# A change to a kernel

A Trainium2 kernel in raw Bass. Each change is traced through the code before it is run; then its result is given, and at the end why.

## The inputs

From the reference program:

~~~python
kernel_name = 'mk_xattn_seq_d1_seqx_r8_1d617c'
~~~

The reference program's inputs, by name, type and shape:

~~~text
x: float32 [64, 64, 256]
ctx_2048: float32 [64, 64, 256]
L0_xattn_ln1_w: float32 [256]
L0_xattn_ln1_b: float32 [256]
L0_xattn_ln2_w: float32 [256]
L0_xattn_ln2_b: float32 [256]
L0_xattn_maa_x: float32 [256]
L0_xattn_maa_w1: float32 [256, 160]
L0_xattn_maa_w2: float32 [5, 32, 256]
L0_xattn_maa_stack: float32 [5, 256]
L0_xattn_time_decay: float32 [256]
L0_xattn_decay_w1: float32 [256, 64]
L0_xattn_decay_w2: float32 [64, 256]
L0_xattn_faaaa: float32 [32, 8]
L0_xattn_Wr: float32 [256, 256]
L0_xattn_Wk: float32 [256, 256]
L0_xattn_Wv: float32 [256, 256]
L0_xattn_Wg: float32 [256, 256]
L0_xattn_Wo: float32 [256, 256]
L0_xattn_gn_w: float32 [256]
L0_xattn_gn_b: float32 [256]
L0_xattn_ffn_maa_k: float32 [256]
L0_xattn_ffn_maa_r: float32 [256]
L0_xattn_ffn_Wk: float32 [256, 256]
L0_xattn_ffn_Wr: float32 [256, 256]
L0_xattn_ffn_Wv: float32 [256, 256]
~~~

## The kernel

This version passes the check below. Parts that the changes do not touch are left out, as marked.

~~~python
from contextlib import ExitStack
import concourse.bass as bass
from concourse import mybir
F32 = mybir.dt.float32
ALU = mybir.AluOpType
ACT = mybir.ActivationFunctionType
B, L, E, H = 64, 64, 256, 32
S = E // H
LORA, DECAY = 32, 64
EPS = 1e-5
LN_EXP = "natural_log_exp_and_others"
ROOT = 16
assert ROOT * ROOT == E
P = 128
FOLD, DFOLD = P // LORA, P // DECAY
HF = E // P
SEQS = [4, 6, 8, 8, 8, 8, 8, 8, 6]
FIRST = [sum(SEQS[:c]) for c in range(len(SEQS))]
NCH = len(SEQS)
NB = 8
T = NB * L
TT = T // P
assert sum(SEQS) == B and all(2 <= n <= NB and n * L % P == 0 for n in SEQS)
G4 = P // H
JH = S // G4
NQ = JH * HF
SUBS = 3
DVE_STEPS = """
    st1.0 nrm1.0 shift.0 cwv.0 cs0.0 mix0.0 mix3.0 mix2.0 mix1.0 a0.0 a1.0 sc0.0 rk.0 mix4.0 shift.1 sc1.0 rs0.0
    bonus.0 mix0.1 mix1.1 rs1.0 a2.0 mix2.1 sc2.0 mix3.1 rs2.0 mix4.1 a3.0 sc3.0 rk.1 rs3.0 bonus.1 shift.2 a0.1
    sc0.1 mix0.2 mix1.2 gate.0 rs0.1 mix2.2 a1.1 a2.1 sc1.1 mix3.2 rs1.1 shift2.0 mix4.2 a3.1 sc2.1 sc3.1 rs2.1
    rk.2 rs3.1 out.0 shift.3 bonus.2 a0.2 sc0.2 gate.1 mix0.3 mix1.3 rs0.2 mix2.3 a1.2 mix3.3 sc1.2 a2.2
    shift2.1 rs1.2 mix4.3 sc2.2 a3.2 rs2.2 sc3.2 rs3.2 rk.3 out.1 a0.3 shift.4 bonus.3 sc0.3 gate.2 mix0.4
    mix1.4 rs0.3 mix2.4 a1.3 mix3.4 sc1.3 rs1.3 a2.3 shift2.2 mix4.4 sc2.3 rs2.3 a3.3 sc3.3 rk.4 rs3.3 out.2
    a0.4 bonus.4 shift.5 sc0.4 gate.3 mix0.5 mix1.5 a1.4 mix2.5 rs0.4 mix3.5 sc1.4 rs1.4 a2.4 shift2.3 mix4.5
    a3.4 sc2.4 sc3.4 rs2.4 rk.5 rs3.4 out.3 a0.5 shift.6 bonus.5 sc0.5 gate.4 mix0.6 mix1.6 rs0.5 mix2.6 a1.5
    mix3.6 sc1.5 a2.5 rs1.5 shift2.4 mix4.6 sc2.5 rs2.5 a3.5 sc3.5 rk.6 rs3.5 a0.6 out.4 shift.7 bonus.6 sc0.6
    gate.5 mix0.7 mix1.7 rs0.6 mix2.7 a1.6 sc1.6 mix3.7 rs1.6 a2.6 shift2.5 a3.6 mix4.7 sc2.6 sc3.6 rs2.6 rs3.6
    rk.7 out.5 shift.8 a0.7 bonus.7 sc0.7 gate.6 mix0.8 mix1.8 rs0.7 a1.7 mix2.8 sc1.7 mix3.8 rs1.7 a2.7
    shift2.6 mix4.8 a3.7 sc2.7 sc3.7 rs2.7 rs3.7 out.6 a0.8 rk.8 sc0.8 a1.8 gate.7 rs0.8 bonus.8 sc1.8 rs1.8
    a2.8 sc2.8 rs2.8 shift2.7 a3.8 sc3.8 rs3.8 gate.8 gate.9 out.7 gate.10 st2.8 st2.9 nrm2.8 st2.10 nrm2.9
    shift2.8 nrm2.10 shift2.9 shift2.10 out.8 out.9 out.10
"""
PE_STEPS = """
    T1.0 W1.0 X01.0 X2.0 X3.0 P0.0 D1.0 P1.0 VS.0 D2.0 T1.1 P3.0 X4.0 CB.0 P4.0 W1.1 X01.1 BO.0 S0.0 P0.1 X2.1
    P1.1 X3.1 S1.0 D1.1 X4.1 P3.1 D2.1 T1.2 S2.0 CB.1 S3.0 P4.1 VR.0 W1.2 X01.2 WI.0 X2.2 WO.0 BO.1 S0.1 P0.2
    X3.2 T2.0 P1.2 X4.2 S1.1 RR.0 D1.2 KK.0 P3.2 D2.2 T1.3 Y2.0 S2.1 S3.1 CB.2 VR.1 P4.2 W1.3 WI.1 X01.3 WO.1
    X2.3 BO.2 S0.2 X3.3 P0.3 X4.3 T2.1 P1.3 D1.3 RR.1 S1.2 P3.3 KK.1 T1.4 D2.3 Y2.1 S2.2 S3.2 CB.3 VR.2 P4.3
    W1.4 WI.2 X01.4 WO.2 X2.4 BO.3 S0.3 X3.4 P0.4 X4.4 T2.2 P1.4 S1.3 RR.2 D1.4 KK.2 P3.4 D2.4 Y2.2 S2.3 T1.5
    S3.3 CB.4 VR.3 P4.4 W1.5 WI.3 X01.5 WO.3 X2.5 BO.4 X3.5 P0.5 S0.4 X4.5 T2.3 S1.4 P1.5 RR.3 D1.5 KK.3 P3.5
    D2.5 Y2.3 T1.6 S2.4 S3.4 CB.5 VR.4 P4.5 W1.6 WI.4 X01.6 WO.4 X2.6 BO.5 S0.5 X3.6 P0.6 T2.4 X4.6 P1.6 S1.5
    RR.4 D1.6 KK.4 D2.6 P3.6 Y2.4 S2.5 T1.7 S3.5 CB.6 VR.5 P4.6 W1.7 WI.5 X01.7 WO.5 X2.7 BO.6 S0.6 X3.7 P0.7
    T2.5 P1.7 X4.7 S1.6 D1.7 RR.5 P3.7 KK.5 D2.7 T1.8 Y2.5 S2.6 S3.6 CB.7 VR.6 P4.7 W1.8 WI.6 X01.8 WO.6 BO.7
    X2.8 S0.7 P0.8 X3.8 T2.6 X4.8 P1.8 S1.7 RR.6 D1.8 D2.8 KK.6 P3.8 Y2.6 S2.7 S3.7 VR.7 CB.8 WI.7 P4.8 WO.7
    BO.8 S0.8 T2.7 S1.8 S2.8 RR.7 KK.7 S3.8 VR.8 Y2.7 WO.8 WO.9 WO.10 T2.8 T2.9 RR.8 T2.10 RR.9 KK.8 RR.10 KK.9
    KK.10 Y2.8 Y2.9 Y2.10
"""
ACT_STEPS = """
    xn.0 st.0 th.0 st.1 thd.0 nrm.0 v.0 k.0 nrm.1 w.0 xn.1 r.0 tg.0 th.1 st.2 v.1 k.1 nrm.2 thd.1 r.1 w.1 xn.2
    sq.0 tg.1 th.2 rstd.0 st.3 st2.0 nrm2.0 v.2 xn2.0 k.2 rr.0 thd.2 nrm.3 r.2 kk.0 xn.3 w.2 sq.1 rstd.1 tg.2
    th.3 st.4 st2.1 nrm2.1 v.3 xn2.1 k.3 thd.3 rr.1 nrm.4 r.3 kk.1 w.3 xn.4 sq.2 rstd.2 tg.3 th.4 st.5 st2.2 v.4
    nrm2.2 xn2.2 k.4 rr.2 nrm.5 thd.4 kk.2 r.4 w.4 xn.5 sq.3 rstd.3 tg.4 th.5 st.6 st2.3 nrm2.3 v.5 xn2.3 k.5
    nrm.6 rr.3 thd.5 kk.3 r.5 w.5 xn.6 sq.4 rstd.4 tg.5 th.6 st.7 st2.4 nrm2.4 v.6 xn2.4 k.6 nrm.7 rr.4 thd.6
    kk.4 w.6 r.6 xn.7 sq.5 rstd.5 tg.6 th.7 st2.5 nrm2.5 v.7 xn2.5 k.7 st.8 thd.7 rr.5 r.7 nrm.8 kk.5 xn.8 w.7
    sq.6 rstd.6 tg.7 th.8 st2.6 nrm2.6 xn2.6 v.8 k.8 thd.8 nrm2.8 rr.6 w.8 kk.6 r.8 sq.7 rstd.7 tg.8 st2.7
    nrm2.7 xn2.7 rr.7 sq.8 kk.7 rstd.8 st2.8 st2.9 st2.10 xn2.8 xn2.9 xn2.10 rr.8 rr.9 rr.10 kk.8 kk.9 kk.10
"""
POOL_STEPS = """
    rd1.0 ad0.0 ad3.0 s00.0 rd1.1 ad0.1 s01.0 rd1.2 ad1.0 s02.0 s03.0 s00.1 s01.1 ad0.2 ad1.1 ad1.2 rd2.0 ad3.1
    rd1.3 ad4.0 ad3.2 ad4.1 s02.1 ad4.2 s03.1 s00.2 s01.2 ad0.3 ad1.3 ay.0 rd1.4 rd2.1 ad3.3 s02.2 ad4.3 s03.2
    s00.3 ad0.4 ay.1 ad1.4 s01.3 rd2.2 s02.3 ad3.4 rd1.5 s03.3 ad4.4 s00.4 s01.4 ad0.5 ad1.5 rd2.3 ad3.5 rd1.6
    ay.2 s02.4 s03.4 ad4.5 ay.3 s00.5 s01.5 ad0.6 ad1.6 rd2.4 ad3.6 s02.5 rd1.7 ad4.6 s03.5 s00.6 ad0.7 s01.6
    ad1.7 ay.4 s02.6 rd2.5 ad3.7 rd1.8 ad4.7 s03.6 s00.7 s01.7 ad0.8 ay.5 ad1.8 s02.7 rd2.6 ad3.8 s03.7 ad4.8
    s00.8 s01.8 s02.8 rd2.7 ay.6 s03.8 ay.7 ay.8 rd2.8 rd2.9 rd2.10
"""
SP_STEPS = """
    lx.0 lx.1 vst.0 lx.2 vl1.0 vl0.0 lx.3 vst.1 lx.4 vl0.1 vl1.1 lr.0 sx2.0 vst.2 vl0.2 lr.1 vl1.2 vst.3 sx2.1
    lx.5 lr.2 vl0.3 vl1.3 vst.4 lx.6 sx2.2 lr.3 vl0.4 vl1.4 vst.5 lx.7 sx2.3 vl0.5 lr.4 vl1.5 vst.6 vl0.6 lx.8
    sx2.4 lr.5 vl1.6 sx2.5 lr.6 vst.7 vl0.7 vl1.7 vst.8 sx2.6 lr.7 vl0.8 vl1.8 sx2.7 lr.8 sx2.8
"""
WARM = {("KK", 1): 6, ("RR", 7): 5, ("RR", 9): 1, ("T1", 0): 2, ("T2", 2): 6, ("T2", 3): 6, ("T2", 4): 6,
        ("T2", 5): 6, ("T2", 6): 6, ("T2", 7): 14, ("T2", 9): 3, ("W1", 0): 1, ("WO", 0): 6, ("WO", 8): 6,
        ("X01", 0): 2}
ADDED = (0, 1, 3, 4)
MIXED = {0: 1, 1: 2, 2: 3, 3: 4, 4: 5}
FILL = 2
BY_DMA = (0, 1, 3, 4)
VECS = ["ln1_w", "ln1_b", "ln2_w", "ln2_b", "maa_x", "maa0", "maa1", "maa2", "maa3", "maa4",
        "time_decay", "u", "gn_w", "gn_b", "ffn_k", "ffn_r"]
COL = {name: HF * n for n, name in enumerate(VECS)}
MIX_K, MIX_W, MIX_V, MIX_R, MIX_G = range(5)
MIXES = [MIX_V, MIX_K, MIX_W, MIX_R, MIX_G]
LARGE = ["Wv", "Wk", "Wr", "Wg", "Wo", "Fr", "Fk", "Fv"]
def extent(c):
    return SEQS[c], SEQS[c] * L, SEQS[c] * L // P
LAST = NCH - 1
PARTS = LAST + SUBS
def part(k):
    if k < LAST:
        return k, 0, extent(k)[1]
    n = extent(LAST)[1] // SUBS
    return LAST, (k - LAST) * n, n
def schedule(text):
    return [(name, int(c)) for name, c in (step.split(".") for step in text.split())]
def build(nc, x, prev, s0, vecs, w1, w2, dw1, dw2, large, consts, rows_in, out):
    vscr = nc.dram_tensor("v_scratch", [2, E * T], F32, kind="Internal").ap()
    with ExitStack() as ctx:
        def sb(name, shape):
            return ctx.enter_context(nc.sbuf_tensor(name, shape, F32))
        def sem(name):
            return ctx.enter_context(nc.semaphore(name))
# ... lines 112 to 129 left out
        var1 = sb("var1", [P, TT])
        rs1 = sb("rs1", [P, TT])
        sh1 = sb("sh1", [P, TT])
        xhat = sb("xhat", [P, TT, E])
        xn = sb("xn", [P, 2, HF, T])
        sx = sb("sx", [P, HF, T])
        mix = sb("mix", [P, HF, T])
        th = sb("th", [P, 2, T])
        x5 = sb("x5", [P, 4, HF, T])
        v_sb = sb("v_sb", [P, JH, T])
        k_sb = sb("k_sb", [P, 2, HF, T])
        r_sb = sb("r_sb", [P, 2, HF, T])
        w_sb = sb("w_sb", [P, 2, HF, NB, L])
        thd = sb("thd", [P, T // DFOLD])
        sg = sb("sg", [P, 2, JH, T])
        bonus = sb("bonus", [P, 2, JH, T])
        vrep = sb("vrep", [P, HF, S * T])
        kv = sb("kv", [P, 2, G4, NB, L])
        att = sb("att", [P, JH, T])
        sq = sb("sq", [P, JH, T])
        rstd = sb("rstd", [P, T])
        xres = sb("xres", [P, TT, E])
        mean2 = sb("mean2", [P, TT])
        bn = sb("bn", [P, max(SUBS, extent(0)[2]), 8])
        var2 = sb("var2", [P, TT])
        rs2 = sb("rs2", [P, TT])
        sh2 = sb("sh2", [P, TT])
        xn2 = sb("xn2", [P, HF, T])
        xk = sb("xk", [P, HF, T])
        xr = sb("xr", [P, HF, T])
        trr = sb("trr", [P, TT, E])
        ob = sb("ob", [P, TT, E])
        pa = ctx.enter_context(nc.psum_tensor("pa", [P, 2, T], F32))
        pb = ctx.enter_context(nc.psum_tensor("pb", [P, 2, T], F32))
        pc = ctx.enter_context(nc.psum_tensor("pc", [P, 2, T], F32))
        patt = ctx.enter_context(nc.psum_tensor("patt", [P, JH, T], F32))
        in_const, in_vec, in_prev, in_w1, in_w2, in_dw, in_s0 = [
            sem(n) for n in ("in_const", "in_vec", "in_prev", "in_w1", "in_w2", "in_dw", "in_s0")]
        in_vk, in_rg, in_late = [sem(n) for n in ("in_vk", "in_rg", "in_late")]
        LARGE_PARTS = [(["Wv", "Wk"], in_vk), (["Wr", "Wg"], in_rg), (["Wo", "Fv"], in_late)]
        x_in = [sem("x_in0"), sem("x_in1")]
        res_in, v_stored, v_in, out_stored = sem("res_in"), sem("v_stored"), sem("v_in"), sem("out_stored")
        inited, s0_put = sem("inited"), sem("s0_put")
        scale1_ready, shift1_ready, scale2_ready, shift2_ready = [sem(n) for n in ("scale1_ready", "shift1_ready", "scale2_ready", "shift2_ready")]
        mean1_ready, var1_ready, xhat_ready, sx_ready, mix_ready = [sem(n) for n in ("mean1_ready", "var1_ready", "xhat_ready", "sx_ready", "mix_ready")]
        mixed, rk_ready, bonus_ready, sg_ready = [sem(n) for n in ("mixed", "rk_ready", "bonus_ready", "sg_ready")]
        mixed_first = [sem(f"mixed_first{n}") for n in range(len(MIXES))]
        x5_ready = {n: sem(f"x5_ready{n}") for n in ADDED}
        x5_added = {n: sem(f"x5_added{n}") for n in ADDED}
        kv_ready, state_ready, rs_ready = [sem(n) for n in ("kv_ready", "state_ready", "rs_ready")]
        bonus_put, scaled, y_ready, x2_ready = [sem(n) for n in ("bonus_put", "scaled", "y_ready", "x2_ready")]
        mean2_ready, var2_ready, xhat2_ready, sx2_ready, xk_ready, xr_ready = [sem(n) for n in ("mean2_ready", "var2_ready", "xhat2_ready", "sx2_ready", "xk_ready", "xr_ready")]
        gated, out_ready, u_put, fv_put, ln_put = [sem(n) for n in ("gated", "out_ready", "u_put", "fv_put", "ln_put")]
        bn_done, bn_summed, moments_ready = [sem(n) for n in ("bn_done", "bn_summed", "moments_ready")]
        bn_done1, bn_summed1, in_spread, spread = [sem(n) for n in ("bn_done1", "bn_summed1", "in_spread", "spread")]
        wv_summed, wv_centered, s0_summed, s0_centered = [sem(n) for n in ("wv_summed", "wv_centered", "s0_summed", "s0_centered")]
        x2_stored, y_added, squared1, squared2 = [sem(n) for n in ("x2_stored", "y_added", "squared1", "squared2")]
        xn_ready, th_ready, v_ready, k_ready, thd_ready, r_ready = [sem(n) for n in ("xn_ready", "th_ready", "v_ready", "k_ready", "thd_ready", "r_ready")]
        e_ready, w_ready, sq_ready, ln_ready, rstd_ready = [sem(n) for n in ("e_ready", "w_ready", "sq_ready", "ln_ready", "rstd_ready")]
        xn2_ready, trr_ready, relu_ready, kk_ready = [sem(n) for n in ("xn2_ready", "trr_ready", "relu_ready", "kk_ready")]
        t1_done, w1_done, x_done, pv_done, pk_done, d1_done, pr_done, d2_done, pg_done, cb_done = [
            sem(n) for n in ("t1_done", "w1_done", "x_done", "pv_done", "pk_done", "d1_done", "pr_done", "d2_done", "pg_done", "cb_done")]
        summed, var_done, wo_done, t2_done, rr_done, kk_done, y2_done = [
            sem(n) for n in ("summed", "var_done", "wo_done", "t2_done", "rr_done", "kk_done", "y2_done")]
        kk_buf, xhat2, sx2, e_buf = sq, ob, sq, mix
        to_rows = att[:, :, 0:P]
        def vec(name, half):
            return vec_sb[:, COL[name] + half:COL[name] + half + 1]
        def weight(name, kt):
            return large_sb[:, LARGE.index(name), kt, :]
        def whole(name):
            return large_sb[:, LARGE.index(name)].rearrange("p a e -> p (a e)")
        def by_seq(ap):
            return ap.rearrange("p (b t) -> p b t", t=L)
        v_in_half = [v_in, sem("v_in1")]
        def x5_slot(n):
            return n % 4
        def wait_mixed(engine, c, n):
            if c == 0:
                engine.wait_ge(mixed_first[n], 1)
            else:
                engine.wait_ge(mixed, 5 * (c - 1) + MIXED[n])
        def mixed_by(c, n):
            return mixed_first[n] if c == 0 else mixed
        def acc(c, first, later):
            return first if c == 0 else later
        def shifted(c):
            return xr if c == 0 else sx
        def rk(c):
            return xk if c == 0 else th
        def dma_adds(c, n):
            return c >= FILL and n in BY_DMA
        def wait_x5(engine, c, n):
            if dma_adds(c, n):
                engine.wait_ge(x5_added[n], 16 * (c + 1 - FILL))
            else:
                engine.wait_ge(x5_ready[n], min(c + 1, FILL) if n in BY_DMA else c + 1)
        def ends(k):
            return min(k, LAST)
        def tiles(k):
            _, at, n = part(k)
            return range(at // P, (at + n) // P)
        def span(k):
            _, at, n = part(k)
            return slice(at, at + n)
        def tile_span(k):
            return slice(tiles(k)[0], tiles(k)[-1] + 1)
        def product(k):
            return pc if k < LAST else (pa, pb, pc)[k - LAST]
        def product_tok(k):
            return product(k)[:, :, :].rearrange("p a (t e) -> p (a t) e", e=E)
        def squares(c):
            return mix if c == LAST else sq
        def tokens(dram, c):
            n = extent(c)[1]
            return dram[FIRST[c] * L:FIRST[c] * L + n, :].rearrange("(t p) e -> p t e", p=P)
        block = ctx.enter_context(nc.Block())
        @block.sync
        def _(sp):
            def scratch(c, p):
                n = extent(c)[1]
                return vscr[p, 0:E * n].rearrange("(h d t) -> h d t", h=H, d=S)
            def load_x(c, p):
                if c >= 2:
                    sp.wait_ge(xhat_ready, c - 1)
                sp.dma_start(x_tok[:, p, 0:extent(c)[2]], tokens(x, c)).then_inc(x_in[p], 16)
            def load_large(names, done):
                lo, hi = LARGE.index(names[0]), LARGE.index(names[-1]) + 1
                sp.dma_start(large_sb[:, lo:hi, :, :], large[:, lo:hi]).then_inc(done, 16)
            def load_next(c, p):
                if c >= 2:
                    load_x(c, p)
            def store_v(c, p):
                sp.wait_ge(v_ready, c + 1)
                for j in range(JH):
                    sp.dma_start(scratch(c, p)[:, G4 * j:G4 * (j + 1), :].rearrange("h d t -> d h t"),
                                 v_sb[:, j, 0:extent(c)[1]]).then_inc(v_stored, 16)
            def load_v(c, p, half):
                sp.wait_ge(v_stored, 16 * JH * (c + 1))
                if c >= 1:
                    sp.wait_ge(kv_ready, NQ * (c - 1) + (NQ - 1 if half == 0 else NQ))
                heads = H // HF
                n = extent(c)[1]
                src = scratch(c, p).rearrange("h d t -> h (d t)")[half * heads:(half + 1) * heads]
                src = src.unsqueeze(1).broadcast_to([heads, S, S * n])
                sp.dma_start(vrep[:, half, 0:S * n], src).then_inc(v_in_half[half], 16)
            def load_res(c, p):
                if c >= 1:
                    sp.wait_ge(x2_stored, 16 * c)
                    sp.wait_ge(xhat2_ready, c)
                sp.dma_start(xres[:, 0:extent(c)[2], :], tokens(x, c)).then_inc(res_in, 16)
            def store_x2(c, p):
                if c < LAST:
                    sp.wait_ge(x2_ready, c + 1)
                    sp.dma_start(tokens(out, c), xres[:, 0:extent(c)[2], :]).then_inc(x2_stored, 16)
                    return
                for k in range(LAST, PARTS):
                    sp.wait_ge(out_ready, k - LAST + 1)
                    sp.dma_start(tokens(out, c)[:, tile_span(k), :], ob[:, tile_span(k), :]).then_inc(out_stored, 16)
            load_x(0, 0)
            sp.dma_start(const_sb[:, :], consts).then_inc(in_const, 16)
# ... lines 291 to 294 left out
            sp.dma_start(w24_sb[:, :, :], w2[:, 1:]).then_inc(in_w2, 16)
            for names, done in LARGE_PARTS[0:2]:
                load_large(names, done)
            sp.dma_start(dw1_sb[:, :, :], dw1).then_inc(in_dw, 16)
            sp.dma_start(dw2_sb[:, :, :], dw2).then_inc(in_dw, 16)
            sp.dma_start(to_rows, rows_in).then_inc(in_spread, 16)
            load_x(1, 1)
            sp.dma_start(s0_sb[:, :, :, :], s0).then_inc(in_s0, 16)
            for names, done in LARGE_PARTS[2:]:
                load_large(names, done)
            stages = {
                "lx": load_next, "vst": store_v, "vl0": lambda c, p: load_v(c, p, 0), "vl1": lambda c, p: load_v(c, p, 1),
                "lr": load_res, "sx2": store_x2}
            for name, c in schedule(SP_STEPS):
                stages[name](c, c % 2)
            sp.wait_ge(x2_stored, 16 * (NCH - 1))
            sp.wait_ge(y_added, 16 * (NCH - 1))
            sp.wait_ge(out_stored, 16 * SUBS)
            sp.wait_ge(v_stored, 16 * JH * NCH)
        @block.gpsimd
        def _(pool):
            pool.memset(w_sb[:, :, :, :, 0:1], 0.0).then_inc(inited, 1)
            pool.memset(eps_sb[:, :], EPS).then_inc(inited, 1)
            pool.memset(eps_row[:, :], E * EPS).then_inc(inited, 1)
            pool.memset(neg_half[:, :], -0.5).then_inc(inited, 1)
            pool.wait_ge(inited, 4)
            def add_xn(c, n):
                if not dma_adds(c, n):
                    return
                wait_mixed(pool, c, n)
                nt = extent(c)[1]
                pool.dma_start(x5[:, x5_slot(n), :, 0:nt], xn[:, c % 2, :, 0:nt], accum_op=ALU.add).then_inc(x5_added[n], 16)
            def scale1(c):
                pool.wait_ge(var1_ready, c + 1)
                if c >= 1:
                    pool.wait_ge(xhat_ready, c)
                n = extent(c)[2]
                pool.tensor_tensor(rs1[:, 0:n], var1[:, 0:n], neg_half[:, 0:n], ALU.pow).then_inc(scale1_ready, 1)
            def scale2(k):
                if k < LAST:
                    pool.wait_ge(var2_ready, k + 1)
                else:
                    pool.wait_ge(moments_ready, k - LAST + 1)
                if k >= 1:
                    pool.wait_ge(xhat2_ready, ends(k))
                t = tile_span(k)
                pool.tensor_tensor(rs2[:, t], var2[:, t], neg_half[:, t], ALU.pow).then_inc(scale2_ready, 1)
            def put_s0(c, q):
                j, half = divmod(q, HF)
                if c > 0 or q >= 2:
                    pool.wait_ge(summed, NQ * c + q - 1)
                if c == 0:
                    pool.wait_ge(s0_centered, HF)
                nb = extent(c)[0]
                pool.tensor_copy(kv[:, q % 2, :, 0:nb, 0],
                                 s0_sb[:, half, G4 * j:G4 * (j + 1), FIRST[c]:FIRST[c] + nb]).then_inc(s0_put, 1)
            def add_y(c):
                if c == LAST:
                    return
                pool.wait_ge(gated, c + 1)
                pool.wait_ge(x2_stored, 16 * (c + 1))
                pool.dma_start(tokens(out, c), trr[:, 0:extent(c)[2], :], accum_op=ALU.add).then_inc(y_added, 16)
            stages = {
                "ay": add_y, **{f"ad{n}": (lambda c, n=n: add_xn(c, n)) for n in ADDED},
                "rd1": scale1, "rd2": scale2,
                **{f"s0{q}": (lambda c, q=q: put_s0(c, q)) for q in range(NQ)}}
            for name, c in schedule(POOL_STEPS):
                stages[name](c)
        @block.vector
        def _(dve):
            def center_wv(c, p):
                dve.wait_ge(in_vk, 16)
                for a in range(HF):
                    wv = weight("Wv", a).rearrange("p (d h) -> p d h", h=H)
                    total = rstd[:, a * H:(a + 1) * H]
                    dve.tensor_reduce(out=total, in_=wv.rearrange("p d h -> p h d"), axis=mybir.AxisListType.X,
                                      op=ALU.add).then_inc(wv_summed, 1)
                    dve.wait_ge(wv_summed, a + 1)
                    dve.scalar_tensor_tensor(out=wv, in0=total.unsqueeze(1).broadcast_to([P, S, H]), scalar=-1.0 / S,
                                             in1=wv, op0=ALU.mult, op1=ALU.add).then_inc(wv_centered, 1)
            def center_s0(c, p):
                dve.wait_ge(in_s0, 16)
                for a in range(HF):
                    state = s0_sb[:, a]
                    total = rstd[:, (a + 1) * B:(a + 2) * B]
                    dve.tensor_reduce(out=total, in_=state.rearrange("p d b -> p b d"), axis=mybir.AxisListType.X,
                                      op=ALU.add).then_inc(s0_summed, 1)
                    dve.wait_ge(s0_summed, a + 1)
                    dve.scalar_tensor_tensor(out=state, in0=total.unsqueeze(1).broadcast_to([P, S, B]), scalar=-1.0 / S,
                                             in1=state, op0=ALU.mult, op1=ALU.add).then_inc(s0_centered, 1)
            def a_moments(c, p):
# ... lines 386 to 395 left out
                dve.tensor_scalar(out=var1[:, 0:n], in0=bn[:, 0:n, 7], scalar1=float(E), scalar2=E * EPS,
                                  op0=ALU.mult, op1=ALU.add).then_inc(var1_ready, 1)
            def a_norm(c, p):
                dve.wait_ge(scale1_ready, 1)
                for t in range(extent(c)[2]):
                    ins = dve.tensor_scalar(out=xhat[:, t, :], in0=x_tok[:, p, t, :], scalar1=bn[:, t, 6:7], scalar2=rs1[:, t:t + 1],
                                            op0=ALU.subtract, op1=ALU.mult)
                ins.then_inc(xhat_ready, 1)
# ... lines 404 to 419 left out
            def mix_half(c, n, a, src):
                g, nt = MIXES[n], extent(c)[1]
                return dve.scalar_tensor_tensor(out=x5[:, x5_slot(n), a, 0:nt], in0=src[:, 0:nt], scalar=vec(f"maa{g}", a),
                                                in1=shifted(c)[:, a, 0:nt], op0=ALU.add, op1=ALU.mult)
            def add_xn(c, n):
                nt = extent(c)[1]
                if not dma_adds(c, n):
                    wait_mixed(dve, c, n)
                    dst = x5[:, x5_slot(n), :, 0:nt]
                    dve.tensor_tensor(dst, dst, xn[:, c % 2, :, 0:nt], ALU.add).then_inc(x5_ready[n], 1)
            def a_mix(c, p, n):
                dve.wait_ge(x_done, 4 * c + (4 if n == 4 else 1))
                if n == 4:
                    dve.wait_ge(pv_done, c + 1)
                elif c >= 1:
                    dve.wait_ge(pg_done if n == 0 else pk_done, c)
                src = pa if n == 0 else pb
                for a in range(HF):
                    ins = mix_half(c, n, a, src[:, a])
                ins.then_inc(mixed_by(c, n), 1)
                add_xn(c, n)
            def a_mix_pair(c, p, a):
                dve.wait_ge(x_done, 4 * c + 2 + a)
                if a == 0 and c >= 1:
                    dve.wait_ge(d1_done, c)
                    dve.wait_ge(pr_done, c)
                mix_half(c, 2, a, pb[:, 0])
                mix_half(c, 3, a, pb[:, 1]).then_inc(mixed, 1)
                if a == HF - 1:
                    add_xn(c, 3)
            def a_mix_first(c, p, n):
                dve.wait_ge(x_done, 3)
                for a in range(HF):
                    ins = mix_half(c, n, a, (pc if n == 2 else patt)[:, a])
                ins.then_inc(mixed_first[n], 1)
                if n == 3:
                    add_xn(c, n)
            def a_rk(c, p):
                dve.wait_ge(r_ready, c + 1)
                dve.wait_ge(k_ready, c + 1)
                if c >= 1:
                    dve.wait_ge(x_done, 4 * (c + 1))
                n = extent(c)[1]
                dve.tensor_tensor(rk(c)[:, :, 0:n], r_sb[:, p, :, 0:n], k_sb[:, p, :, 0:n], ALU.mult).then_inc(rk_ready, 1)
            def a_bonus(c, p):
                dve.wait_ge(cb_done, c + 1)
                if c >= 2:
                    dve.wait_ge(bonus_put, c - 1)
                n = extent(c)[1]
                dve.tensor_tensor(bonus[:, p, :, 0:n], v_sb[:, :, 0:n], acc(c, pc, pb)[:, 0:1, 0:n].broadcast_to([P, JH, n]), ALU.mult).then_inc(bonus_ready, 1)
            def b_products(c, p, q):
# ... lines 471 to 488 left out
                vv = vrep[:, half, 0:S * n].rearrange("p (d b t) -> p d b t", d=S, t=L)
                dve.tensor_tensor(made, vv[:, G4 * j:G4 * (j + 1), :, 0:L - 1], kk, ALU.mult).then_inc(kv_ready, 1)
            def b_scan(c, p, q):
                dve.wait_ge(kv_ready, NQ * c + q + 1)
                dve.wait_ge(s0_put, NQ * c + q + 1)
                dve.wait_ge(w_ready, c + 1)
                nb = extent(c)[0]
                for d in range(G4):
                    flat = kv[:, q % 2, d, 0:nb].rearrange("p b t -> p (b t)")
                    ins = dve.tensor_tensor_scan(flat, w_sb[:, p, q % HF, 0:nb].rearrange("p b t -> p (b t)"), flat, 0.0, ALU.mult, ALU.add)
                ins.then_inc(state_ready, 1)
            def b_read(c, p, q):
                dve.wait_ge(state_ready, NQ * c + q + 1)
                dve.wait_ge(r_ready, c + 1)
                nb, n = extent(c)[0:2]
                flat = kv[:, q % 2, :, 0:nb].rearrange("p d b t -> p d (b t)")
                dve.tensor_tensor(flat, flat, r_sb[:, p, q % HF:q % HF + 1, 0:n].broadcast_to([P, G4, n]), ALU.mult).then_inc(rs_ready, 1)
# ... lines 506 to 520 left out
            def c_moments(k, _):
                dve.wait_ge(x2_ready, k + 1)
                t = tiles(k)[0]
                dve.bn_stats(out=bn[:, t, 0:6], in_=xres[:, t, :]).then_inc(bn_done, 1)
                dve.wait_ge(bn_done, k - LAST + 1)
                dve.bn_aggr(out=bn[:, t, 6:8], in_=bn[:, t, 0:6]).then_inc(bn_summed, 1)
                dve.wait_ge(bn_summed, k - LAST + 1)
                dve.wait_ge(xhat2_ready, LAST)
                dve.tensor_scalar(out=var2[:, t:t + 1], in0=bn[:, t, 7:8], scalar1=float(E), scalar2=E * EPS,
                                  op0=ALU.mult, op1=ALU.add).then_inc(moments_ready, 1)
            def c_norm(k, _):
                dve.wait_ge(scale2_ready, k + 1)
                dve.wait_ge(t2_done, LAST)
                t = tiles(k)[0]
                dve.tensor_scalar(out=xhat2[:, t, :], in0=xres[:, t, :], scalar1=bn[:, t, 6:7], scalar2=rs2[:, t:t + 1],
                                  op0=ALU.subtract, op1=ALU.mult).then_inc(xhat2_ready, 1)
            def c_shift(k, _):
                dve.wait_ge(xn2_ready, k + 1)
# ... lines 539 to 546 left out
                for dst, name, done in ((xr, "ffn_r", xr_ready), (xk, "ffn_k", xk_ready)):
                    for a in range(HF):
                        ins = dve.scalar_tensor_tensor(out=dst[:, a, span(k)], in0=sx2[:, a, span(k)], scalar=vec(name, a),
                                                       in1=xn2[:, a, span(k)], op0=ALU.mult, op1=ALU.add)
                    ins.then_inc(done, 1)
            def c_out(k, _):
                dve.wait_ge(y2_done, k + 1)
                dve.wait_ge(trr_ready, k + 1)
                n = part(k)[2]
                made = trr[:, tile_span(k), :]
                dve.scalar_tensor_tensor(out=made, in0=made, scalar=1.0, in1=product_tok(k)[:, 0:n // P],
                                         op0=ALU.add, op1=ALU.mult).then_inc(gated, 1)
                if k >= LAST:
                    dve.wait_ge(gated, k + 1)
                    dve.wait_ge(t2_done, k + 1)
                    dve.tensor_tensor(ob[:, tile_span(k), :], made, xres[:, tile_span(k), :], ALU.add).then_inc(out_ready, 1)
            dve.wait_ge(in_vec, 16)
            stages = {
# ... lines 565 to 570 left out
                **{f"sc{q}": (lambda c, p, q=q: b_scan(c, p, q)) for q in range(NQ)},
                **{f"rs{q}": (lambda c, p, q=q: b_read(c, p, q)) for q in range(NQ)},
                "gate": c_gate, "st2": c_moments, "nrm2": c_norm, "shift2": c_shift, "out": c_out}
            for name, c in schedule(DVE_STEPS):
                stages[name](c, c % 2)
        @block.scalar
        def _(act):
            def moments(count, used, over, src, mean, var, scratch, mean_ready, squared, var_ready, done):
                if used:
                    act.wait_ge(done, used)
                for t in over:
                    ins = act.activation(scratch[:, t, :], src[:, t, :], ACT.Copy, scale=-1.0 / E, accum_out=mean[:, t:t + 1])
                ins.then_inc(mean_ready, 1)
                variance(count, over, src, mean, var, scratch, mean_ready, squared, var_ready)
            def variance(count, over, src, mean, var, scratch, mean_ready, squared, var_ready):
                act.wait_ge(mean_ready, count)
                for t in over:
                    ins = act.activation(scratch[:, t, :], src[:, t, :], ACT.Square, bias=mean[:, t:t + 1], accum_out=var[:, t:t + 1])
                ins.then_inc(squared, 1)
                act.wait_ge(squared, count)
                sums = var[:, over[0]:over[-1] + 1]
                act.activation(sums, sums, ACT.Identity, bias=eps_row[:, 0:1]).then_inc(var_ready, 1)
            def a_moments(c, p):
                if c == 0:
                    return
                act.wait_ge(x_in[p], 16 * (c // 2 + 1))
                act.wait_ge(t1_done, c)
                moments(c, c, range(extent(c)[2]), x_tok[:, p], mean1, var1, xhat, mean1_ready, squared1, var1_ready, xhat_ready)
            def c_moments(k, _):
                act.wait_ge(wo_done, k + 1)
                if k >= LAST:
                    act.activation(xres[:, tile_span(k), :], product_tok(k)[:, 0:1], ACT.Copy).then_inc(x2_ready, 1)
                    return
                if k >= 1:
                    act.wait_ge(t2_done, k)
                    act.wait_ge(xhat2_ready, k)
                for t in tiles(k):
                    ins = act.activation(xres[:, t, :], product_tok(k)[:, t], ACT.Copy, accum_out=sh2[:, t:t + 1])
                ins.then_inc(x2_ready, 1)
                act.wait_ge(x2_ready, k + 1)
                n = tile_span(k)
                act.activation(mean2[:, n], sh2[:, n], ACT.Copy, scale=-1.0 / E).then_inc(mean2_ready, 1)
                variance(k + 1, tiles(k), xres, mean2, var2, xhat2, mean2_ready, squared2, var2_ready)
            def normalize(scales, count, over, src, mean, rs, sh, dst, scale_ready, shift_ready, done):
                act.wait_ge(scale_ready, scales)
                for t in over:
                    ins = act.activation(sh[:, t:t + 1], mean[:, t:t + 1], ACT.Copy, scale=rs[:, t:t + 1])
                ins.then_inc(shift_ready, 1)
                act.wait_ge(shift_ready, count)
                for t in over:
                    ins = act.activation(dst[:, t, :], src[:, t, :], ACT.Identity, scale=rs[:, t:t + 1],
                                         bias=sh[:, t:t + 1])
                ins.then_inc(done, 1)
            def a_norm(c, p):
                if c == 0:
                    return
                normalize(c + 1, c, range(extent(c)[2]), x_tok[:, p], mean1, rs1, sh1, xhat, scale1_ready, shift1_ready, xhat_ready)
            def c_norm(k, _):
                if k >= LAST:
                    return
                normalize(k + 1, k + 1, tiles(k), xres, mean2, rs2, sh2, xhat2, scale2_ready, shift2_ready, xhat2_ready)
            def a_xn(c, p):
                act.wait_ge(t1_done, c + 1)
                if c >= 2:
                    for n in ADDED:
                        wait_x5(act, c - 2, n)
                    act.wait_ge(mix_ready, c - 1)
                    act.wait_ge(d1_done, c - 1)
                n = extent(c)[1]
                for a in range(HF):
                    ins = act.activation(xn[:, p, a, 0:n], (pb if c == 1 else pa)[:, a, 0:n], ACT.Identity, bias=vec("ln1_b", a), scale=vec("ln1_w", a))
                ins.then_inc(xn_ready, 1)
            def put_u():
                act.wait_ge(in_const, 16)
                for a in range(HF):
                    ins = act.activation(sum_u_wide[:, a], sum_u_wide[:, a], ACT.Copy, scale=vec("u", a))
                ins.then_inc(u_put, 1)
            def a_tanh(c, p):
# ... lines 649 to 655 left out
                n = extent(c)[1]
                act.activation(th[:, 0, 0:n], pb[:, 0, 0:n], ACT.Tanh)
                act.activation(th[:, 1, 0:n // FOLD], pb[:, 1, 0:n // FOLD], ACT.Tanh).then_inc(th_ready, 1)
            def a_v(c, p):
                act.wait_ge(pv_done, c + 1)
                if c >= 1:
                    act.wait_ge(bonus_ready, c)
                    act.wait_ge(v_stored, 16 * JH * c)
                n = extent(c)[1]
                act.activation(v_sb[:, :, 0:n], pa[:, :, 0:n], ACT.Copy).then_inc(v_ready, 1)
            def a_k(c, p):
                act.wait_ge(pk_done, c + 1)
                if c >= 2:
                    act.wait_ge(kv_ready, NQ * (c - 1))
                n = extent(c)[1]
                act.activation(k_sb[:, p, :, 0:n], acc(c, pb, pa)[:, :, 0:n], ACT.Copy).then_inc(k_ready, 1)
            def a_thd(c, p):
                act.wait_ge(d1_done, c + 1)
                nf = extent(c)[1] // DFOLD
                act.activation(thd[:, 0:nf], acc(c, pc, pa)[:, 0, 0:nf], ACT.Tanh).then_inc(thd_ready, 1)
            def a_r(c, p):
                act.wait_ge(pr_done, c + 1)
                if c >= 2:
                    act.wait_ge(rs_ready, NQ * (c - 1))
                n = extent(c)[1]
                act.activation(r_sb[:, p, :, 0:n], acc(c, pc, pa)[:, :, 0:n], ACT.Copy).then_inc(r_ready, 1)
            def a_w(c, p):
                act.preload_act_table_set(LN_EXP)
                act.wait_ge(d2_done, c + 1)
                if c >= 1:
                    act.wait_ge(w_ready, c)
                nb, n = extent(c)[0:2]
                for a in range(HF):
                    ins = act.activation(e_buf[:, a, 0:n], acc(c, pc, pb)[:, a, 0:n], ACT.Exp, bias=vec("time_decay", a))
                ins.then_inc(e_ready, 1)
                act.wait_ge(e_ready, c + 1)
# ... lines 692 to 695 left out
                act.activation(w_sb[:, p, :, 0:nb, 1:L],
                               e_buf[:, :, 0:n].rearrange("p a (b t) -> p a b t", t=L)[:, :, :, 0:L - 1],
                               ACT.Exp, scale=-1.0).then_inc(w_ready, 1)
            def a_gate(c, p):
                act.wait_ge(pg_done, c + 1)
                if c >= 2:
                    act.wait_ge(y_ready, c - 1)
                n = extent(c)[1]
                act.activation(sg[:, p, :, 0:n], pa[:, :, 0:n], ACT.Silu).then_inc(sg_ready, 1)
            def c_sq(c, p):
                act.wait_ge(summed, NQ * (c + 1))
                if c >= 1 and c != LAST:
                    act.wait_ge(y2_done, c)
                n = extent(c)[1]
                act.activation(squares(c)[:, :, 0:n], patt[:, :, 0:n], ACT.Square).then_inc(sq_ready, 1)
            def c_rstd(c, p):
                if c in (0, LAST):
                    act.preload_act_table_set(LN_EXP)
                act.wait_ge(var_done, c + 1)
                if c >= 1:
                    act.wait_ge(scaled, c)
                n = extent(c)[1]
                act.activation(rstd[:, 0:n], product(c)[:, 1, 0:n], ACT.Ln, bias=eps_sb[:, 0:1]).then_inc(ln_ready, 1)
                act.wait_ge(ln_ready, c + 1)
                act.activation(rstd[:, 0:n], rstd[:, 0:n], ACT.Exp, scale=-0.5).then_inc(rstd_ready, 1)
                if c == LAST:
                    act.preload_act_table(ACT.Tanh)
            def c_xn(k, _):
                act.wait_ge(t2_done, k + 1)
                if k >= 1:
                    act.wait_ge(xk_ready, ends(k))
                n = part(k)[2]
                for a in range(HF):
                    ins = act.activation(xn2[:, a, span(k)], product(k)[:, a, 0:n], ACT.Identity, bias=vec("ln2_b", a), scale=vec("ln2_w", a))
                ins.then_inc(xn2_ready, 1)
            def c_rr(k, _):
                act.wait_ge(rr_done, k + 1)
                if k == 0:
                    act.wait_ge(in_late, 16)
                    act.activation(whole("Fv"), whole("Fv"), ACT.Copy, scale=0.5).then_inc(fv_put, 1)
                else:
                    act.wait_ge(y_added, 16 * ends(k))
                n = part(k)[2]
                act.activation(trr[:, tile_span(k), :], product_tok(k)[:, 0:n // P], ACT.Tanh, scale=0.5).then_inc(trr_ready, 1)
            def c_kk(k, _):
                act.wait_ge(kk_done, k + 1)
                if k >= 1:
                    act.wait_ge(y2_done, ends(k))
                n = part(k)[2]
                made = kk_buf[:, :, span(k)]
                act.activation(made, product(k)[:, :, 0:n], ACT.Relu).then_inc(relu_ready, 1)
                act.wait_ge(relu_ready, k + 1)
                act.activation(made, made, ACT.Square).then_inc(kk_ready, 1)
            act.wait_ge(in_vec, 16)
            for name in ("ln1_w", "ln2_w"):
                both = vec_sb[:, COL[name]:COL[name] + HF]
                ins = act.activation(both, both, ACT.Copy, scale=float(ROOT))
            ins.then_inc(ln_put, 1)
            act.wait_ge(ln_put, 1)
            act.wait_ge(inited, 4)
            stages = {
                "st": a_moments, "st2": c_moments, "nrm": a_norm, "xn": a_xn, "th": a_tanh, "v": a_v, "k": a_k, "thd": a_thd, "r": a_r, "w": a_w, "tg": a_gate,
                "sq": c_sq, "rstd": c_rstd, "nrm2": c_norm, "xn2": c_xn, "rr": c_rr, "kk": c_kk}
            for name, c in schedule(ACT_STEPS):
                stages[name](c, c % 2)
        @block.tensor
        def _(pe):
            def warm(name, k, dst, free, count):
                if WARM.get((name, k)):
                    if count:
                        pe.wait_ge(free, count)
                    for _ in range(WARM[name, k]):
                        pe.matmul(dst[:, 0, 0:2 * P], ident, const_sb[:, 0:2 * P], start=True, stop=True)
            def transposes(over, dst, src, done):
                for a in range(HF):
                    for i, t in enumerate(over):
                        ins = pe.transpose(dst[:, a, i * P:(i + 1) * P], src[:, t, a * P:(a + 1) * P], ident)
                ins.then_inc(done, 1)
            def project(dst, w, src, done):
                n = src.shape[-1]
                for m in range(HF):
                    for a in range(HF):
                        ins = pe.matmul(dst[:, m, 0:n], w(a)[:, m * P:(m + 1) * P], src[:, a, :], start=(a == 0), stop=(a == HF - 1))
                ins.then_inc(done, 1)
            def project_tok(k, w, src, done):
                for i, t in enumerate(tiles(k)):
                    for a in range(HF):
                        ins = pe.matmul(product_tok(k)[:, i], src[:, a, t * P:(t + 1) * P], w(a), start=(a == 0), stop=(a == HF - 1))
                ins.then_inc(done, 1)
            def t1(c, p):
                warm("T1", c, patt, scaled, c)
                pe.wait_ge(xhat_ready, c + 1)
                if c == 1:
                    pe.wait_ge(k_ready, 1)
                elif c >= 1:
                    pe.wait_ge(r_ready, c)
                transposes(range(extent(c)[2]), pb if c == 1 else pa, xhat, t1_done)
            def w1_unit(c, p):
                warm("W1", c, patt, scaled, c)
# ... lines 795 to 810 left out
            def lora_half(c, n, a, dst):
                g, nt = MIXES[n], extent(c)[1]
                rows = slice(g * LORA, (g + 1) * LORA)
                return pe.matmul(dst[:, 0:nt], w2_sb[rows, a * P:(a + 1) * P], th[rows, 0, 0:nt], start=True, stop=True)
# ... lines 815 to 826 left out
            def x23(c, p, a):
                if c >= 1:
                    pe.wait_ge(mixed, 5 * (c - 1) + 2 + a)
                lora_half(c, 2, a, acc(c, pc[:, a], pb[:, 0]))
                lora_half(c, 3, a, acc(c, patt[:, a], pb[:, 1])).then_inc(x_done, 1)
            def x4(c, p):
# ... lines 833 to 841 left out
                ins.then_inc(x_done, 1)
            def p_unit(c, p, n, name, freed, done):
                wait_x5(pe, c, n)
                if c == 0 and n in (0, 3):
                    pe.wait_ge(in_vk if n == 0 else in_rg, 16)
                if c == 0 and n == 0:
                    pe.wait_ge(wv_centered, HF)
                if c == 0:
                    held, count = {0: (mixed_first[0], 1), 1: (mixed_first[1], 1), 3: (e_ready, 1), 4: (kv_ready, HF)}[n]
                    pe.wait_ge(held, count)
                elif freed is not None:
                    pe.wait_ge(freed, c + 1)
# ... lines 854 to 895 left out
            def cb(c, p):
                pe.wait_ge(rk_ready, c + 1)
                if c == 0:
                    pe.wait_ge(u_put, 1)
                pe.wait_ge(e_ready, c + 1)
                n = extent(c)[1]
                for a in range(HF):
                    ins = pe.matmul(acc(c, pc, pb)[:, 0, 0:n], sum_u_wide[:, a, :], rk(c)[:, a, 0:n], start=(a == 0), stop=(a == HF - 1))
                ins.then_inc(cb_done, 1)
            def bonus_in(c, p):
                pe.wait_ge(bonus_ready, c + 1)
                if c >= 1:
                    pe.wait_ge(scaled, c)
                else:
                    pe.wait_ge(kv_ready, 2)
                n = extent(c)[1]
                for j in range(JH):
                    ins = pe.matmul(patt[:, j, 0:n], ident, bonus[:, p, j, 0:n], start=True, stop=False)
                ins.then_inc(bonus_put, 1)
            def sums(c, p, q):
                j, half = divmod(q, HF)
                pe.wait_ge(rs_ready, NQ * c + q + 1)
                nb, n = extent(c)[0:2]
                for d in range(G4):
                    ins = pe.matmul(patt[d * H:(d + 1) * H, j, 0:n], sum_k[:, half, :],
                                    kv[:, q % 2, d, 0:nb].rearrange("p b t -> p (b t)"), start=False, stop=(half == HF - 1))
                ins.then_inc(summed, 1)
            def var(c, p):
                pe.wait_ge(sq_ready, c + 1)
                if c == LAST:
                    pe.wait_ge(sg_ready, c + 1)
                elif c >= 1:
                    pe.wait_ge(gated, c)
                n = extent(c)[1]
                for j in range(JH):
                    ins = pe.matmul(product(c)[:, 1, 0:n], head_mean, squares(c)[:, j, 0:n], start=(j == 0), stop=(j == JH - 1))
                ins.then_inc(var_done, 1)
            def wi(k, _):
                warm("WO", k, product(k), ln_ready, k + 1)
                pe.wait_ge(ln_ready, k + 1)
                pe.wait_ge(res_in, 16 * (k + 1))
                held = len(tiles(k))
                for i in range(0, held, 2):
                    bank = slice(i, min(i + 2, held))
                    pe.matmul(product_tok(k)[:, bank], ident, xres[:, bank, :], start=True, stop=False)
# ... lines 941 to 957 left out
            def t2(k, _):
                warm("T2", k, product(k), x2_ready, k + 1)
                pe.wait_ge(xhat2_ready, k + 1)
                transposes(tiles(k), product(k), xhat2, t2_done)
            def rr(k, _):
                warm("RR", k, product(k), xn2_ready, k + 1)
                pe.wait_ge(xr_ready, k + 1)
                project_tok(k, lambda a: weight("Fr", a), xr, rr_done)
            def kk(k, _):
                warm("KK", k, product(k), trr_ready, k + 1)
                pe.wait_ge(xk_ready, k + 1)
                pe.wait_ge(trr_ready, k + 1)
                project(product(k), lambda a: weight("Fk", a), xk[:, :, span(k)], kk_done)
            def y2(k, _):
                pe.wait_ge(kk_ready, k + 1)
                if k == 0:
                    pe.wait_ge(fv_put, 1)
                project_tok(k, lambda a: weight("Fv", a), kk_buf, y2_done)
# ... lines 976 to 987 left out
def kernel(x, ctx_2048, **w):
# ... lines 989 to 993 left out
    def halves(a):
        return np.ascontiguousarray(a.reshape(HF, P, -1).transpose(1, 0, 2))
    def dh(a):
        return a.reshape(*a.shape[:-1], H, S).swapaxes(-1, -2).reshape(a.shape)
# ... lines 998 to 1025 left out
    for name in list(arrays):
        a = np.ascontiguousarray(arrays.pop(name))
        arrays["in_" + name] = a
        args.append(nc.dram_tensor("in_" + name, a.shape, F32, kind="ExternalInput").ap())
    args.append(nc.dram_tensor("out", (B * L, E), F32, kind="ExternalOutput").ap())
# ... lines 1031 to 1034 left out
~~~

## The check

Each version is built for the chip and then run in the instruction-level simulator with its race detector on. The run must end, and the outputs must be finite and agree with the reference within bounds. A version can fail by a data race, a semaphore race, a deadlock, NaN or inf, wrong values, a read of memory that it has not written, or a refusal by the build. The simulator fills memory that was never written with NaN and refuses most reads of bytes that still belong to an earlier tile.

## Change 1, to the kernel above

~~~diff
--- before.py
+++ after.py
@@ -56,22 +56,23 @@
     KK.10 Y2.8 Y2.9 Y2.10
 """
 ACT_STEPS = """
-    xn.0 st.0 th.0 st.1 thd.0 nrm.0 v.0 k.0 nrm.1 w.0 xn.1 r.0 tg.0 th.1 st.2 v.1 k.1 nrm.2 thd.1 r.1 w.1 xn.2
-    sq.0 tg.1 th.2 rstd.0 st.3 st2.0 nrm2.0 v.2 xn2.0 k.2 rr.0 thd.2 nrm.3 r.2 kk.0 xn.3 w.2 sq.1 rstd.1 tg.2
-    th.3 st.4 st2.1 nrm2.1 v.3 xn2.1 k.3 thd.3 rr.1 nrm.4 r.3 kk.1 w.3 xn.4 sq.2 rstd.2 tg.3 th.4 st.5 st2.2 v.4
-    nrm2.2 xn2.2 k.4 rr.2 nrm.5 thd.4 kk.2 r.4 w.4 xn.5 sq.3 rstd.3 tg.4 th.5 st.6 st2.3 nrm2.3 v.5 xn2.3 k.5
-    nrm.6 rr.3 thd.5 kk.3 r.5 w.5 xn.6 sq.4 rstd.4 tg.5 th.6 st.7 st2.4 nrm2.4 v.6 xn2.4 k.6 nrm.7 rr.4 thd.6
-    kk.4 w.6 r.6 xn.7 sq.5 rstd.5 tg.6 th.7 st2.5 nrm2.5 v.7 xn2.5 k.7 st.8 thd.7 rr.5 r.7 nrm.8 kk.5 xn.8 w.7
-    sq.6 rstd.6 tg.7 th.8 st2.6 nrm2.6 xn2.6 v.8 k.8 thd.8 nrm2.8 rr.6 w.8 kk.6 r.8 sq.7 rstd.7 tg.8 st2.7
-    nrm2.7 xn2.7 rr.7 sq.8 kk.7 rstd.8 st2.8 st2.9 st2.10 xn2.8 xn2.9 xn2.10 rr.8 rr.9 rr.10 kk.8 kk.9 kk.10
+    ro1.0 xn.0 st.0 th.0 st.1 thd.0 nrm.0 v.0 k.0 nrm.1 w.0 xn.1 r.0 tg.0 th.1 st.2 v.1 k.1 nrm.2 thd.1 r.1 w.1
+    xn.2 sq.0 tg.1 th.2 rstd.0 st.3 st2.0 nrm2.0 v.2 xn2.0 k.2 rr.0 thd.2 nrm.3 r.2 kk.0 xn.3 w.2 sq.1 rstd.1
+    tg.2 th.3 st.4 st2.1 nrm2.1 v.3 xn2.1 k.3 thd.3 rr.1 nrm.4 r.3 kk.1 w.3 xn.4 sq.2 rstd.2 tg.3 th.4 st.5
+    st2.2 v.4 nrm2.2 xn2.2 k.4 rr.2 nrm.5 thd.4 kk.2 r.4 w.4 xn.5 sq.3 rstd.3 tg.4 th.5 st.6 st2.3 nrm2.3 v.5
+    xn2.3 k.5 nrm.6 rr.3 thd.5 kk.3 r.5 w.5 xn.6 sq.4 rstd.4 tg.5 th.6 st.7 st2.4 nrm2.4 v.6 xn2.4 k.6 nrm.7
+    rr.4 thd.6 kk.4 w.6 r.6 xn.7 sq.5 rstd.5 tg.6 th.7 st2.5 nrm2.5 v.7 xn2.5 k.7 st.8 thd.7 rr.5 r.7 nrm.8 kk.5
+    xn.8 w.7 sq.6 rstd.6 tg.7 th.8 st2.6 nrm2.6 xn2.6 v.8 k.8 thd.8 nrm2.8 rr.6 w.8 kk.6 r.8 sq.7 rstd.7 tg.8
+    st2.7 nrm2.7 xn2.7 rr.7 sq.8 kk.7 rstd.8 st2.8 st2.9 ro2.8 st2.10 ro2.10 ro2.9 xn2.8 xn2.9 xn2.10 rr.8 rr.9
+    rr.10 kk.8 kk.9 kk.10
 """
 POOL_STEPS = """
-    rd1.0 ad0.0 ad3.0 s00.0 rd1.1 ad0.1 s01.0 rd1.2 ad1.0 s02.0 s03.0 s00.1 s01.1 ad0.2 ad1.1 ad1.2 rd2.0 ad3.1
-    rd1.3 ad4.0 ad3.2 ad4.1 s02.1 ad4.2 s03.1 s00.2 s01.2 ad0.3 ad1.3 ay.0 rd1.4 rd2.1 ad3.3 s02.2 ad4.3 s03.2
-    s00.3 ad0.4 ay.1 ad1.4 s01.3 rd2.2 s02.3 ad3.4 rd1.5 s03.3 ad4.4 s00.4 s01.4 ad0.5 ad1.5 rd2.3 ad3.5 rd1.6
-    ay.2 s02.4 s03.4 ad4.5 ay.3 s00.5 s01.5 ad0.6 ad1.6 rd2.4 ad3.6 s02.5 rd1.7 ad4.6 s03.5 s00.6 ad0.7 s01.6
-    ad1.7 ay.4 s02.6 rd2.5 ad3.7 rd1.8 ad4.7 s03.6 s00.7 s01.7 ad0.8 ay.5 ad1.8 s02.7 rd2.6 ad3.8 s03.7 ad4.8
-    s00.8 s01.8 s02.8 rd2.7 ay.6 s03.8 ay.7 ay.8 rd2.8 rd2.9 rd2.10
+    ad0.0 ad3.0 s00.0 rd1.1 ad0.1 s01.0 rd1.2 ad1.0 s02.0 s03.0 s00.1 s01.1 ad0.2 ad1.1 ad1.2 rd2.0 ad3.1 rd1.3
+    ad4.0 ad3.2 ad4.1 s02.1 ad4.2 s03.1 s00.2 s01.2 ad0.3 ad1.3 ay.0 rd1.4 rd2.1 ad3.3 s02.2 ad4.3 s03.2 s00.3
+    ad0.4 ay.1 ad1.4 s01.3 rd2.2 s02.3 ad3.4 rd1.5 s03.3 ad4.4 s00.4 s01.4 ad0.5 ad1.5 rd2.3 ad3.5 rd1.6 ay.2
+    s02.4 s03.4 ad4.5 ay.3 s00.5 s01.5 ad0.6 ad1.6 rd2.4 ad3.6 s02.5 rd1.7 ad4.6 s03.5 s00.6 ad0.7 s01.6 ad1.7
+    ay.4 s02.6 rd2.5 ad3.7 rd1.8 ad4.7 s03.6 s00.7 s01.7 ad0.8 ay.5 ad1.8 s02.7 rd2.6 ad3.8 s03.7 ad4.8 s00.8
+    s01.8 s02.8 rd2.7 ay.6 s03.8 ay.7 ay.8
 """
 SP_STEPS = """
     lx.0 lx.1 vst.0 lx.2 vl1.0 vl0.0 lx.3 vst.1 lx.4 vl0.1 vl1.1 lr.0 sx2.0 vst.2 vl0.2 lr.1 vl1.2 vst.3 sx2.1
@@ -176,6 +177,7 @@
         mixed_first = [sem(f"mixed_first{n}") for n in range(len(MIXES))]
         x5_ready = {n: sem(f"x5_ready{n}") for n in ADDED}
         x5_added = {n: sem(f"x5_added{n}") for n in ADDED}
+        log1_ready, log2_ready = sem("log1_ready"), sem("log2_ready")
         kv_ready, state_ready, rs_ready = [sem(n) for n in ("kv_ready", "state_ready", "rs_ready")]
         bonus_put, scaled, y_ready, x2_ready = [sem(n) for n in ("bonus_put", "scaled", "y_ready", "x2_ready")]
         mean2_ready, var2_ready, xhat2_ready, sx2_ready, xk_ready, xr_ready = [sem(n) for n in ("mean2_ready", "var2_ready", "xhat2_ready", "sx2_ready", "xk_ready", "xr_ready")]
@@ -326,15 +328,12 @@
                 pool.dma_start(x5[:, x5_slot(n), :, 0:nt], xn[:, c % 2, :, 0:nt], accum_op=ALU.add).then_inc(x5_added[n], 16)
             def scale1(c):
                 pool.wait_ge(var1_ready, c + 1)
-                if c >= 1:
+                if c >= 2:
                     pool.wait_ge(xhat_ready, c)
                 n = extent(c)[2]
                 pool.tensor_tensor(rs1[:, 0:n], var1[:, 0:n], neg_half[:, 0:n], ALU.pow).then_inc(scale1_ready, 1)
             def scale2(k):
-                if k < LAST:
-                    pool.wait_ge(var2_ready, k + 1)
-                else:
-                    pool.wait_ge(moments_ready, k - LAST + 1)
+                pool.wait_ge(var2_ready, k + 1)
                 if k >= 1:
                     pool.wait_ge(xhat2_ready, ends(k))
                 t = tile_span(k)
@@ -611,6 +610,18 @@
                 n = tile_span(k)
                 act.activation(mean2[:, n], sh2[:, n], ACT.Copy, scale=-1.0 / E).then_inc(mean2_ready, 1)
                 variance(k + 1, tiles(k), xres, mean2, var2, xhat2, mean2_ready, squared2, var2_ready)
+            def root(var, logs, rs, over, made, count, done):
+                act.activation(logs[:, over], var[:, over], ACT.Ln).then_inc(made, 1)
+                act.wait_ge(made, count)
+                act.activation(rs[:, over], logs[:, over], ACT.Exp, scale=-0.5).then_inc(done, 1)
+            def a_root(c, p):
+                act.wait_ge(var1_ready, 1)
+                root(var1, sh1, rs1, slice(0, extent(0)[2]), log1_ready, 1, scale1_ready)
+            def c_root(k, _):
+                act.wait_ge(moments_ready, k - LAST + 1)
+                if k == LAST:
+                    act.wait_ge(xhat2_ready, LAST)
+                root(var2, sh2, rs2, tile_span(k), log2_ready, k - LAST + 1, scale2_ready)
             def normalize(scales, count, over, src, mean, rs, sh, dst, scale_ready, shift_ready, done):
                 act.wait_ge(scale_ready, scales)
                 for t in over:
@@ -718,8 +729,6 @@
                 act.activation(rstd[:, 0:n], product(c)[:, 1, 0:n], ACT.Ln, bias=eps_sb[:, 0:1]).then_inc(ln_ready, 1)
                 act.wait_ge(ln_ready, c + 1)
                 act.activation(rstd[:, 0:n], rstd[:, 0:n], ACT.Exp, scale=-0.5).then_inc(rstd_ready, 1)
-                if c == LAST:
-                    act.preload_act_table(ACT.Tanh)
             def c_xn(k, _):
                 act.wait_ge(t2_done, k + 1)
                 if k >= 1:
@@ -746,6 +755,7 @@
                 act.activation(made, product(k)[:, :, 0:n], ACT.Relu).then_inc(relu_ready, 1)
                 act.wait_ge(relu_ready, k + 1)
                 act.activation(made, made, ACT.Square).then_inc(kk_ready, 1)
+            act.preload_act_table_set(LN_EXP)
             act.wait_ge(in_vec, 16)
             for name in ("ln1_w", "ln2_w"):
                 both = vec_sb[:, COL[name]:COL[name] + HF]
@@ -755,7 +765,7 @@
             act.wait_ge(inited, 4)
             stages = {
                 "st": a_moments, "st2": c_moments, "nrm": a_norm, "xn": a_xn, "th": a_tanh, "v": a_v, "k": a_k, "thd": a_thd, "r": a_r, "w": a_w, "tg": a_gate,
-                "sq": c_sq, "rstd": c_rstd, "nrm2": c_norm, "xn2": c_xn, "rr": c_rr, "kk": c_kk}
+                "sq": c_sq, "rstd": c_rstd, "nrm2": c_norm, "xn2": c_xn, "rr": c_rr, "kk": c_kk, "ro1": a_root, "ro2": c_root}
             for name, c in schedule(ACT_STEPS):
                 stages[name](c, c % 2)
         @block.tensor
~~~

### Trace

1. Hunks in order.
   - ACT_STEPS: `ro1.0` is put first. `ro2.8`, `ro2.10`, `ro2.9` go into the tail, in that order. `rd1.0`, `rd2.8`, `rd2.9` and `rd2.10` leave POOL_STEPS.
   - New semaphores `log1_ready` and `log2_ready`.
   - `scale1` waits on `xhat_ready` only for c >= 2. `scale2` loses its `moments_ready` branch.
   - New `root`, `a_root` and `c_root` on ACT touch var1/sh1/rs1 and var2/sh2/rs2, and increment `scale1_ready` and `scale2_ready`.
   - The Tanh preload in `c_rstd` is dropped, and an LN_EXP preload is added before `in_vec`.
   - The stages table gains two entries.

2. Start-up, `ro1.0`. It does `act.wait_ge(var1_ready, 1)`. The first increment is DVE's in `st1.0`, the first DVE step. Part of that a_moments is left out, but its final tensor_scalar into `var1[:, 0:n]` carries the increment. `extent(0)` is (4, 256, 2), so Ln reads var1[:, 0:2] and writes sh1[:, 0:2]. Exp then waits for `log1_ready` 1, reads those bytes and writes rs1[:, 0:2]. var1 already holds E*var + E*EPS, as the Pool pow needed, and exp(-0.5 ln v) is v^-0.5, so the value stays the same. The operands are SBUF fp32 on ScalarE, which is legal. DVE `nrm1.0` waits for `scale1_ready` 1, so rs1 is written before it is read.

3. Can Pool's `rd1.1` now increment `scale1_ready` before ACT does, or overwrite rs1 while DVE reads it? It waits for `var1_ready` 2. The second increment is at the end of ACT `st.1`, which comes after `act.wait_ge(t1_done, 1)` and `act.wait_ge(done, used)` with done = `xhat_ready`, used = 1. `xhat_ready` 1 comes from DVE `nrm1.0`, itself after `scale1_ready` 1. So ACT's increment, DVE's read and only then Pool's write form a chain. The removed wait is covered transitively.

4. sh1 in `nrm.1`: the Copy into sh1 follows `scale1_ready` 2, long after Exp consumed the logs. DVE's chunk 0 norm uses bn and rs1 and never reads sh1. var1 is rewritten in `st.1` after the `log1_ready` wait has shown that Ln finished. No conflict there.

5. Remaining Pool trips: `rd1.2` waits for `var1_ready` 3 and `xhat_ready` 2. `rd2.0` to `rd2.7` use k < 8, so the `var2_ready` wait is the same one as before. With rd2.8..10 gone, counts 9, 10 and 11 of `scale2_ready` must come from ACT.

6. Tail constants: NCH = 9, LAST = 8, SUBS = 3, PARTS = 11. Parts 8, 9 and 10 cover tiles 0, 1 and 2 of chunk 8 (384 tokens, 128 each). ACT order is `rstd.8 st2.8 st2.9 ro2.8 st2.10 ro2.10 ro2.9 xn2.8`.

7. `ro2.8`: waits `moments_ready` 1. DVE `st2.8` gives it after `x2_ready` 9 (ACT `st2.8`) and `xhat2_ready` 8 (ACT `nrm2.7`, already issued). It then waits `xhat2_ready` 8, so old readers of rs2 and sh2 have finished. Ln makes `log2_ready` 1, the wait for 8-8+1 = 1 passes, and Exp takes `scale2_ready` to 9. Pool's eighth increment is already in, because `nrm2.7` waited for 8.

8. Does DVE reach `st2.10`? Its order is `st2.8 st2.9 nrm2.8 st2.10 nrm2.9`. `nrm2.8` needs `scale2_ready` 9, which `ro2.8` gave, and `t2_done` 8. ACT `st2.10` needs `wo_done` 11; PE issues `WO.8 WO.9 WO.10` before `T2.8`. Its `x2_ready` 11 releases DVE `st2.10`, and `moments_ready` reaches 3.

9. `ro2.10` runs next on ACT. `act.wait_ge(moments_ready, 3)` passes. `root` is called with count = `k - LAST + 1` = 3. Its Ln raises `log2_ready` from 1 to 2. It then executes `act.wait_ge(made, count)`, which is `log2_ready` >= 3.

10. Who can supply the third increment? `log2_ready` is incremented only by the Ln inside `c_root`, which is called for k = 8, 10 and 9. The only one left is `ro2.9`, behind this wait in ACT's own program order. The count assumes part order 8, 9, 10, while the schedule puts 10 ahead of 9. ACT never passes the wait.

11. Consequences: Exp for part 10 and both instructions of `ro2.9` never issue. `scale2_ready` stays at 9, so DVE `nrm2.9` (needs 10) stalls. PE `T2.8` may finish, since `nrm2.8` gave `xhat2_ready` 9, but ACT `xn2.8` is behind the blocked wait. SP's final `out_stored` wait for 48 is never met.

12. Other places: dropping the Tanh preload and adding the LN_EXP preload change table timing, and no printed wait depends on them. The sh2 columns for parts 8 to 10 have no other writer there, since ACT's `c_moments` and `c_norm` return early for k >= LAST. Lines left out in c_gate and c_shift cannot increment `log2_ready`, because the name is new and the diff shows its only use.

13. Weighing: the start-up hand-over of `scale1_ready` holds through the `t1_done`/`xhat_ready` chain. The tail has a self-wait on ACT that is met on every schedule, and nothing before it was found to race. The forecast is a hang at `ro2.10`, waiting for `log2_ready` to reach 3 while it stands at 2.

Verdict before the run: it deadlocks (chance of passing: 2 in 100).

### Result

The version deadlocked.

~~~text
DeadlockException: Deadlock detected!
simulate(): machine quiescent with 36 timeline(s) still parked — deadlock:
  core 0 I-1473: parked on SemWait { wait: SyncWait { sync_type: semaphore, id: 120, ant_name: Some("scale2_ready"), wait_mode: sem_ge_imm, wait_value: Some(10), wait_reg: None }, receive_overhead_ns: 11 }
  core 0 I-202: parked on SemWait { wait: SyncWait { sync_type: semaphore, id: 160, ant_name: Some("out_ready"), wait_mode: sem_ge_imm, wait_value: Some(1), wait_reg: None }, receive_overhead_ns: 0 }
  core 0 I-2398: parked on SemWait { wait: SyncWait { sync_type: semaphore, id: 145, ant_name: Some("log2_ready"), wait_mode: sem_ge_imm, wait_value: Some(3), wait_reg: None }, receive_overhead_ns: 8 }
  core 0 I-3939: parked on SemWait { wait: SyncWait { sync_type: semaphore, id: 155, ant_name: Some("xhat2_ready"), wait_mode: sem_ge_imm, wait_value: Some(10), wait_reg: None }, receive_overhead_ns: 29 }
[cut]
~~~

## Trying a fix

Step 10 found it: `I-2398` is ACT in `ro2.10`, parked on `log2_ready` 3 ahead of its own `ro2.9`. `scale2_ready` 10, `xhat2_ready` 10 and `out_ready` 1 follow; the rest is cut. `scale2_ready` also counts in part order, so the schedule must be swapped.

~~~diff
--- before.py
+++ after.py
@@ -64,5 +64,5 @@
     rr.4 thd.6 kk.4 w.6 r.6 xn.7 sq.5 rstd.5 tg.6 th.7 st2.5 nrm2.5 v.7 xn2.5 k.7 st.8 thd.7 rr.5 r.7 nrm.8 kk.5
     xn.8 w.7 sq.6 rstd.6 tg.7 th.8 st2.6 nrm2.6 xn2.6 v.8 k.8 thd.8 nrm2.8 rr.6 w.8 kk.6 r.8 sq.7 rstd.7 tg.8
-    st2.7 nrm2.7 xn2.7 rr.7 sq.8 kk.7 rstd.8 st2.8 st2.9 ro2.8 st2.10 ro2.10 ro2.9 xn2.8 xn2.9 xn2.10 rr.8 rr.9
+    st2.7 nrm2.7 xn2.7 rr.7 sq.8 kk.7 rstd.8 st2.8 st2.9 ro2.8 st2.10 ro2.9 ro2.10 xn2.8 xn2.9 xn2.10 rr.8 rr.9
     rr.10 kk.8 kk.9 kk.10
 """
~~~

With `ro2.9` first, `log2_ready` 2 and 3 come from the Ln just ahead of each wait, and `scale2_ready` 10 now means that rs2 for tile 1 is written. DVE can supply `moments_ready` 2 and 3, because `nrm2.8` needs only `ro2.8`. The remaining risk is a fault in the never-run end of the tail: the table change before `rr.8`, or left-out lines. The printed waits there hold. Chance of passing: 92 in 100.

The patched version passed the check.

The pass confirms that parts 8 to 10 run through with `ro2.9` first; the patched version was not run on a chip. The patch cures the fault and gives up nothing of the change. Two phrases go too far. "`nrm2.8` needs only `ro2.8`": it also has `dve.wait_ge(t2_done, LAST)`, already met there. "the schedule must be swapped": a semaphore per part in place of the counts would also do.

## Why change 1 failed

A wait for a count cannot be met when an increment that it needs stands behind it in the same engine's program; this comes from the code. Before the change Pool ran `rd2.8 rd2.9 rd2.10` in part order and had no wait between a Ln and an Exp. The Trainium skill's page on debugging hangs names unsatisfiable semaphore waits as a cause, so a chip would hang too (not run).

The trace in hindsight. The forecast was right, and steps 9 and 10 decided it. SP is parked already at `out_ready` >= 1, earlier than the final `out_stored` wait that step 11 names; both stay unmet. The patched version has the same start-up hand-over as steps 2 to 4, and no race was reported there, which agrees with the chain through `xhat_ready` 1 but settles nothing about the chip. In step 13, "met on every schedule" can only mean that the wait is reached on every schedule; it is satisfied on none.

To carry over. When a step that counts its semaphore by its index is added to a hand-ordered schedule, replay the order on that engine and compare each wait's count with the increments issued so far, since a step placed ahead of a lower index can wait for an increment behind itself.
